# A change to a kernel

A Trainium2 kernel in raw Bass. Each change is traced through the code before it is run; then its result is given, and at the end why.

## The inputs

From the reference program:

~~~python
kernel_name = 'mk_dlrm_tower_d1_rec_r8_031a1e'
~~~

The reference program's inputs, by name, type and shape:

~~~text
dense_ctx: float32 [1024, 16]
ids: int32 [1024, 16]
tbl_0: float32 [1000, 256]
tbl_1: float32 [1250, 256]
tbl_2: float32 [1250, 256]
tbl_3: float32 [1000, 256]
tbl_4: float32 [1000, 256]
tbl_5: float32 [1000, 256]
tbl_6: float32 [1250, 256]
tbl_7: float32 [12500, 256]
tbl_8: float32 [1000, 256]
tbl_9: float32 [1250, 256]
tbl_10: float32 [12500, 256]
tbl_11: float32 [1250, 256]
tbl_12: float32 [12500, 256]
tbl_13: float32 [12500, 256]
tbl_14: float32 [12500, 256]
tbl_15: float32 [12500, 256]
W_top1: float32 [64, 512]
b_top1: float32 [512]
W_top2: float32 [512, 256]
b_top2: float32 [256]
W_top3: float32 [256, 1]
L0_rec_Ws: float32 [3, 16, 256]
L0_rec_bs: float32 [3, 16]
~~~

## The kernel

This version passes the check below.

~~~python
from contextlib import ExitStack
import concourse.bass as bass
from concourse import mybir
ALU = mybir.AluOpType
ACT = mybir.ActivationFunctionType
F32 = mybir.dt.float32
I32 = mybir.dt.int32
AX_X = mybir.AxisListType.X
P = 128
B = 1024
F = 16
E = 256
HALVES = E // P
FE = HALVES * P
TILES = B // P
STEPS = F // 2
LAYERS = 3
CTX = 16
H_IN = LAYERS * F + CTX
H1 = 512
H2 = 256
MAIN = [4 * j for j in range(STEPS)]
RING = sum(MAIN[:STEPS - 1])
SLOT = [sum(MAIN[:j]) if j < STEPS - 1 else MAIN[1] + MAIN[2] for j in range(STEPS)]
GROUP = 4
GROUP_SLOT = [SLOT[j] + GROUP * i for j in range(STEPS) for i in range(MAIN[j] // GROUP)]
ROUNDS = len(GROUP_SLOT) // 4
ROUND_STEP = [min(j for j in range(STEPS) if sum(MAIN[:j + 1]) >= 4 * GROUP * (r + 1)) for r in range(ROUNDS)]
DIAG_ROUND = ROUNDS - 2
ODD_ROUND = ROUNDS + 1
N_ROUND = ROUNDS + 2
BANKS = 5
BANK_OF_PRODUCTS = [(0, 0), (0, 1), (1, 0), (1, 1), (2, 0), (2, 1), (3, 1)]
BANK_ROUND = [1, 3, 6, 7, ODD_ROUND]
BANK_COLS = [GROUP * P] * 4 + [2 * P]
SUM_SLOTS = sum(BANK_COLS) // P
POOL_G_FIRST = [0] * STEPS
POOL_G = [0, 0, 1, 1, 2, 2, 3, 2]
POOL_G_LAST = [0, 1, 2, 3, 3, 4, 4, 4]
GATHERED_AT = [[], [], [0], [1, 2], [3], [4], [], [5, 6, 7]]
N_DVE = STEPS
N_POOL = sum(g > 0 for g in POOL_G)
XBANKS = 4
ACC_OF_BANK = [0, 1, 1, 0, 1]
ACC_OF_PT = 0
SETUP_STEPS = 10
SHARED = 6
def pool_features(t):
    if isinstance(t, int) and t in (0, TILES - 1):
        return POOL_G_LAST if t else POOL_G_FIRST
    return POOL_G
def pool_count(t, j):
    if isinstance(t, int) and t == 0:
        return 0
    return N_POOL * (t - 1) + sum(g > 0 for g in pool_features(t)[:j + 1])
def place(r):
    return r if r < DIAG_ROUND else r + 1
def rounds_of(slots):
    return [i // 4 for i, first in enumerate(GROUP_SLOT) if any(first <= s < first + GROUP for s in slots)]
def last_round(slots, before=ROUNDS):
    return place(max(r for r in rounds_of(slots) if r < before))
def build(nc, dense_ctx, ids, tables, W_top1, b_top1, W_top2, b_top2, W_top3, Ws, bs, out):
    with ExitStack() as ctx:
        def sb(name, shape, dt=F32):
            return ctx.enter_context(nc.sbuf_tensor(name, shape, dt))
        def ps(name, shape, dt=F32):
            return ctx.enter_context(nc.psum_tensor(name, shape, dt))
        def sem(name):
            return ctx.enter_context(nc.semaphore(name))
        idx = sb("idx", [P, 2, F], I32)
        rows = sb("rows", [P, F, E])
        xt = sb("xt", [P, 2, F, FE])
        prod = sb("prod", [P, RING, FE])
        diag = sb("diag", [P, F, FE])
        odd = sb("odd", [P, STEPS, FE])
        relu0 = sb("relu0", [P, SUM_SLOTS, P])
        pt = sb("pt", [P, GROUP * P])
        y = sb("y", [P, 2, F // 4, F // 2, 4 * F])
        h = sb("h", [P, 2, P])
        ident = sb("ident", [P, P])
        fold = sb("fold", [P, 2 * F])
        z0_part = sb("z0_part", [P, P])
        second = sb("second", [P, 1])
        w_rows = sb("w_rows", [LAYERS * F, E])
        w0 = sb("w0", [P, HALVES, 2, 2 * F])
        w0_half = sb("w0_half", [P, HALVES, 2 * F])
        w12 = sb("w12", [P, HALVES, 2 * F])
        bias_all = sb("bias_all", [P, LAYERS * F])
        bias_masked = sb("bias_masked", [P, F])
        bias0 = sb("bias0", [P, 1])
        bias0_2nd = sb("bias0_2nd", [P, 1])
        bias_bank = sb("bias_bank", [P, 3])
        vec_rows = sb("vec_rows", [8, P])
        vec = sb("vec", [P, 8])
        w1 = sb("w1", [H_IN, H1])
        w2 = sb("w2", [P, H1 // P, H2])
        h_t = sb("h_t", [H_IN, P])
        hid1 = sb("hid1", [P, H1 // P, P])
        hid2 = sb("hid2", [P, H2 // P, P])
        score = sb("score", [1, B])
        x_ps = [ps(f"x_ps{i}", [P, 2, FE]) for i in range(XBANKS)]
        acc = [ps(f"acc{i}", [P, GROUP * P]) for i in range(2)]
        p_ps = ps("p_ps", [P, F // 4, 2, F, 4])
        mlp = ps("mlp", [P, H1])
        late_banks = [bank[:, :, :].rearrange("p f e -> p (f e)") for bank in x_ps[1:4]]
        idx_loaded = [sem(f"idx_loaded{i}") for i in range(2)]
        ctx_loaded = [sem(f"ctx_loaded{i}") for i in range(2)]
        weights_loaded = sem("weights_loaded")
        rows_landed = [sem(f"rows_landed{j}") for j in range(STEPS)]
        zeroed = sem("zeroed")
        ident_ready = sem("ident_ready")
        setup_turned = sem("setup_turned")
        setup_copied = sem("setup_copied")
        setup_step = sem("setup_step")
        turned = sem("turned")
        copied = sem("copied")
        squared = sem("squared")
        dve_mult = sem("dve_mult")
        pool_mult = sem("pool_mult")
        odd_mult = sem("odd_mult")
        rounds_done = sem("rounds_done")
        projected = sem("projected")
        relued = sem("relued")
        pt_copied = sem("pt_copied")
        z0_summed = sem("z0_summed")
        z0_copied = sem("z0_copied")
        z0_folded = sem("z0_folded")
        z0_ready = sem("z0_ready")
        p_ready = sem("p_ready")
        y_ready = sem("y_ready")
        y_summed = sem("y_summed")
        y_shared = sem("y_shared")
        h_turned = sem("h_turned")
        h_copied = sem("h_copied")
        hid1_ready = sem("hid1_ready")
        hid1_relued = sem("hid1_relued")
        hid2_ready = sem("hid2_ready")
        hid2_relued = sem("hid2_relued")
        zero_ready = sem("zero_ready")
        score_ready = sem("score_ready")
        score_copied = sem("score_copied")
        out_written = sem("out_written")
        ids_t = ids.rearrange("(t p) f -> t p f", p=P)
        ctx_t = dense_ctx.rearrange("(t p) c -> t p c", p=P)
        def need(eng, semaphore, value):
            if not isinstance(value, int) or value > 0:
                eng.wait_ge(semaphore, value)
        def over_tiles(eng, tile):
            for t in range(3):
                tile(t, t % 2)
            with eng.Fori(0, (TILES - 4) // 2) as pair:
                tile(2 * pair + 3, 1)
                tile(2 * pair + 4, 0)
            tile(TILES - 1, (TILES - 1) % 2)
        def loads(t, parity):
            return 8 * (t - parity) + 16
        def scaled(t, layer, half, i):
            if is_last(t):
                return 4 * t + 3 * (layer - 1) + (3 if half else 2 if i >= F // 4 else 1)
            return 4 * t + 2 * (layer - 1) + half + 1
        def slots_of(j, features, others):
            return [SLOT[j] + 2 * j * f + g for f in features for g in others]
        def free_slots(eng, t, j, slots):
            if j == STEPS - 1:
                eng.wait_ge(rounds_done, N_ROUND * t + last_round(slots, before=ROUNDS - 2) + 1)
            elif not is_first(t):
                eng.wait_ge(rounds_done, N_ROUND * (t - 1) + last_round(slots) + 1)
        def is_first(t):
            return isinstance(t, int) and t == 0
        def is_last(t):
            return isinstance(t, int) and t == TILES - 1
        def exists(t):
            return not isinstance(t, int) or 0 <= t < TILES
        def mlp_bank(t):
            if isinstance(t, int) and t >= TILES - 3:
                return late_banks[t - (TILES - 3)]
            return mlp
        def tower(t, c):
            if is_last(t):
                return (late_banks[2], late_banks[0], acc[0], acc[1])[c][:, 0:P]
            return mlp_bank(t)[:, c * P:(c + 1) * P]
        def chunks(t, n, c):
            return n * t + (c + 1 if is_last(t) else n)
        block = ctx.enter_context(nc.Block())
        @block.sync
        def _(sp):
            sp.dma_start(idx[:, 0, :], ids_t[0]).then_inc(idx_loaded[0], 16)
            sp.dma_start(idx[:, 1, :], ids_t[1]).then_inc(idx_loaded[1], 16)
            sp.dma_start(w_rows[:, :], Ws.rearrange("l o e -> (l o) e")).then_inc(weights_loaded, 16)
            sp.dma_start(vec_rows[0:4, :], b_top1.rearrange("(c p) -> c p", p=P)).then_inc(weights_loaded, 16)
            sp.dma_start(vec_rows[4:6, :], b_top2.rearrange("(c p) -> c p", p=P)).then_inc(weights_loaded, 16)
            sp.dma_start(vec_rows[6:8, :], W_top3.rearrange("(c p) o -> c (p o)", p=P)).then_inc(weights_loaded, 16)
            sp.dma_start(bias_all[:, :], bs.rearrange("l o -> (l o)").partition_broadcast(P)).then_inc(weights_loaded, 16)
            sp.dma_start(w1[:, :], W_top1).then_inc(weights_loaded, 16)
            sp.dma_start(w2[:, :, :], W_top2.rearrange("(c p) n -> p c n", p=P)).then_inc(weights_loaded, 16)
            sp.dma_start(h[:, 0, LAYERS * F:H_IN], ctx_t[0]).then_inc(ctx_loaded[0], 16)
            sp.dma_start(h[:, 1, LAYERS * F:H_IN], ctx_t[1]).then_inc(ctx_loaded[1], 16)
            def load_idx(t, parity):
                sp.wait_ge(turned, STEPS * (t - 1))
                sp.dma_start(idx[:, parity, :], ids_t[t]).then_inc(idx_loaded[parity], 16)
            def load_ctx(t, parity):
                sp.wait_ge(h_turned, t - 1)
                sp.dma_start(h[:, parity, LAYERS * F:H_IN], ctx_t[t]).then_inc(ctx_loaded[parity], 16)
            load_idx(2, 0)
            load_idx(3, 1)
            with sp.Fori(0, TILES // 2 - 2) as pair:
                for parity in range(2):
                    load_idx(2 * pair + 4 + parity, parity)
                    load_ctx(2 * pair + 2 + parity, parity)
            load_ctx(TILES - 2, 0)
            load_ctx(TILES - 1, 1)
            sp.wait_ge(score_copied, TILES)
            sp.dma_start(out.rearrange("b o -> o b"), score[:, :]).then_inc(out_written, 16)
            sp.wait_ge(out_written, 16)
        @block.gpsimd
        def _(pool):
            pool.memset(ident[:, :], 0.0).then_inc(zeroed, 1)
            pool.wait_ge(zeroed, 1)
            pool.affine_select(out=ident[:, :], in_=ident[:, :], compare_op=ALU.not_equal, fill=1.0,
                               base=0, pattern=[[-1, P]], channel_multiplier=1).then_inc(ident_ready, 1)
            def gather(parity, j):
                for f in (2 * j, 2 * j + 1):
                    pool.indirect_dma_start(
                        out=rows[:, f, :], out_offset=None, in_=tables[f],
                        in_offset=bass.IndirectOffsetOnAxis(ap=idx[:, parity, f:f + 1], axis=0),
                    ).then_inc(rows_landed[j], 16)
            def multiply(t, parity, j):
                pool.wait_ge(copied, STEPS * t + j + 1)
                n = pool_features(t)[j]
                free_slots(pool, t, j, slots_of(j, (0, 1), range(n)))
                new_x = xt[:, parity, 2 * j:2 * j + 2, :]
                old_x = xt[:, parity, 0:n, :]
                out_ = prod[:, SLOT[j]:SLOT[j] + MAIN[j], :].rearrange("p (f g) e -> p f g e", f=2)[:, :, 0:n, :]
                if n == 1:
                    pool.tensor_tensor(out_[:, :, 0, :], old_x.to_broadcast([P, 2, FE]), new_x,
                                       ALU.mult).then_inc(pool_mult, 1)
                else:
                    pool.tensor_tensor(out_, old_x.unsqueeze(1).to_broadcast([P, 2, n, FE]),
                                       new_x.unsqueeze(2).to_broadcast([P, 2, n, FE]),
                                       ALU.mult).then_inc(pool_mult, 1)
            def multiply_odd(t, parity):
                pool.wait_ge(copied, STEPS * t + STEPS)
                need(pool, rounds_done, N_ROUND * t)
                by_pair = xt[:, parity, :, :].rearrange("p (j two) e -> p j two e", two=2)
                pool.tensor_tensor(odd[:, :, :], by_pair[:, :, 0, :], by_pair[:, :, 1, :],
                                   ALU.mult).then_inc(odd_mult, 1)
            def tile(t, parity):
                for j in range(STEPS):
                    if j == 2 and exists(t + 1):
                        pool.wait_ge(idx_loaded[1 - parity], loads(t + 1, 1 - parity))
                    if pool_features(t)[j]:
                        multiply(t, parity, j)
                    if j == STEPS - 1 and not is_first(t):
                        multiply_odd(t, parity)
                    if exists(t + 1):
                        for g in GATHERED_AT[j]:
                            if is_first(t):
                                pool.wait_ge(turned, g + 1)
                            gather(1 - parity, g)
                if is_first(t):
                    multiply_odd(t, parity)
            pool.wait_ge(idx_loaded[0], 16)
            for j in range(STEPS):
                gather(0, j)
            over_tiles(pool, tile)
        @block.scalar
        def _(act):
            act.wait_ge(setup_step, 2)
            act.wait_ge(setup_turned, 1)
            for half in range(HALVES):
                turned_w = mlp[:, half * 64:half * 64 + LAYERS * F]
                act.copy(w0[:, half, 0, 0:F], turned_w[:, 0:F])
                act.copy(w0[:, half, 1, F:2 * F], turned_w[:, 0:F])
                act.mul(w0_half[:, half, 0:F], turned_w[:, 0:F], 0.5)
                act.copy(w12[:, half, :], turned_w[:, F:3 * F])
            act.copy(vec[:, :], mlp[:, P:P + 8]).then_inc(setup_copied, 1)
            def features(t, parity, j):
                act.wait_ge(turned, STEPS * t + j + 1)
                if j == 0 and exists(t - 2):
                    act.wait_ge(projected, t - 1)
                    act.wait_ge(odd_mult, t - 1)
                act.copy(xt[:, parity, 2 * j:2 * j + 2, :], x_ps[j % XBANKS][:, :, :]).then_inc(copied, 1)
            def squares(t, parity, q):
                if q == 0:
                    need(act, rounds_done, N_ROUND * (t - 1) + DIAG_ROUND + 1 if exists(t - 1) else 0)
                act.wait_ge(copied, STEPS * t + 2 * q + 2)
                act.activation(diag[:, 4 * q:4 * q + 4, :], xt[:, parity, 4 * q:4 * q + 4, :],
                               ACT.Square).then_inc(squared, 1)
            def relu_bank(t, k):
                act.wait_ge(rounds_done, N_ROUND * t + BANK_ROUND[k] + 1)
                if k == 0 and exists(t - 1):
                    act.wait_ge(z0_summed, t)
                n = BANK_COLS[k] // P
                act.activation(relu0[:, GROUP * k:GROUP * k + n, :].rearrange("p n b -> p (n b)"),
                               acc[ACC_OF_BANK[k]][:, 0:BANK_COLS[k]], ACT.Relu,
                               bias=bias_bank[:, max(k - 2, 0):max(k - 2, 0) + 1], scale=2.0).then_inc(relued, 1)
            def copy_pt(t):
                act.wait_ge(projected, t + 1)
                need(act, p_ready, t)
                act.copy(pt[:, :], acc[ACC_OF_PT][:, :]).then_inc(pt_copied, 1)
            def copy_z0_part(t):
                act.wait_ge(z0_summed, t + 1)
                act.copy(z0_part[:, :], mlp[:, 0:P]).then_inc(z0_copied, 1)
            def copy_z0(t, parity):
                act.wait_ge(z0_folded, t + 1)
                act.wait_ge(ctx_loaded[parity], loads(t, parity))
                act.copy(h[:, parity, 0:F], mlp[:, 0:F]).then_inc(z0_ready, 1)
            def sum_layer(t, parity, layer, half, outputs=F // 2):
                for i in range(outputs):
                    if i == 0 or is_last(t) and half == 0 and i == F // 4:
                        act.wait_ge(y_ready, scaled(t, layer, half, i))
                    o = layer * F + half * (F // 2) + i
                    last = act.activation(y[:, half, :, i, :], y[:, half, :, i, :], ACT.Relu,
                                          bias=bias_all[:, o:o + 1], accum_out=h[:, parity, o:o + 1])
                last.then_inc(y_summed, 1)
            def copy_h(t):
                act.wait_ge(h_turned, t + 1)
                act.copy(h_t[:, :], tower(t, 0)[0:H_IN, :]).then_inc(h_copied, 1)
            def relu_hid1(t):
                for c in range(H1 // P):
                    act.wait_ge(hid1_ready, chunks(t, H1 // P, c))
                    act.activation(hid1[:, c, :], tower(t, c), ACT.Relu,
                                   bias=vec[:, c:c + 1]).then_inc(hid1_relued, 1)
            def relu_hid2(t):
                for c in range(H2 // P):
                    act.wait_ge(hid2_ready, chunks(t, H2 // P, c))
                    act.activation(hid2[:, c, :], tower(t, c), ACT.Relu,
                                   bias=vec[:, 4 + c:5 + c]).then_inc(hid2_relued, 1)
            def copy_score(t):
                act.wait_ge(score_ready, t + 1)
                act.copy(score[:, bass.ts(t, P)], tower(t, 2)[0:1, :]).then_inc(score_copied, 1)
            def tile(t, parity):
                one, two, three = exists(t - 1), exists(t - 2), exists(t - 3)
                other = 1 - parity
                features(t, parity, 3)
                features(t, parity, 4)
                if three:
                    copy_h(t - 3)
                if one:
                    relu_bank(t - 1, 2)
                if two:
                    sum_layer(t - 2, parity, 1, 1)
                features(t, parity, 5)
                if three:
                    relu_hid1(t - 3)
                if one:
                    relu_bank(t - 1, 3)
                features(t, parity, 6)
                if one:
                    relu_bank(t - 1, 4)
                features(t, parity, 7)
                if three:
                    relu_hid2(t - 3)
                squares(t, parity, 0)
                if three:
                    copy_score(t - 3)
                if two:
                    sum_layer(t - 2, parity, 2, 0)
                if exists(t + 1):
                    features(t + 1, other, 0)
                squares(t, parity, 1)
                if one:
                    copy_z0_part(t - 1)
                relu_bank(t, 0)
                if two:
                    sum_layer(t - 2, parity, 2, 1)
                if one:
                    copy_z0(t - 1, other)
                if exists(t + 1):
                    features(t + 1, other, 1)
                copy_pt(t)
                squares(t, parity, 2)
                if exists(t + 1):
                    features(t + 1, other, 2)
                relu_bank(t, 1)
                squares(t, parity, 3)
                if one:
                    sum_layer(t - 1, other, 1, 0)
            def finish(t, parity):
                other = 1 - parity
                relu_bank(t, 2)
                sum_layer(t - 1, other, 1, 1, F // 2 - SHARED)
                copy_h(t - 2)
                relu_bank(t, 3)
                relu_bank(t, 4)
                relu_hid1(t - 2)
                sum_layer(t - 1, other, 2, 0)
                sum_layer(t - 1, other, 2, 1, F // 2 - SHARED)
                relu_hid2(t - 2)
                copy_h(t - 1)
                sum_layer(t, parity, 1, 0)
                sum_layer(t, parity, 1, 1, F // 2 - SHARED)
                copy_score(t - 2)
                relu_hid1(t - 1)
                sum_layer(t, parity, 2, 0)
                relu_hid2(t - 1)
                sum_layer(t, parity, 2, 1, F // 2 - SHARED)
                copy_score(t - 1)
                copy_h(t)
                relu_hid1(t)
                relu_hid2(t)
                copy_score(t)
            for j in range(3):
                features(0, 0, j)
            act.wait_ge(setup_step, SETUP_STEPS)
            over_tiles(act, tile)
            finish(TILES - 1, (TILES - 1) % 2)
        @block.vector
        def _(dve):
            dve.memset(w0[:, :, :, :], 0.0).then_inc(setup_step, 1)
            dve.memset(w0_half[:, :, :], 0.0).then_inc(setup_step, 1)
            dve.memset(h[:, :, H_IN:P], 0.0)
            dve.memset(fold[:, F:2 * F], 0.0)
            steps = [2]
            def link(instruction):
                instruction.then_inc(setup_step, 1)
                steps[0] += 1
                dve.wait_ge(setup_step, steps[0])
            dve.wait_ge(ident_ready, 1)
            dve.wait_ge(weights_loaded, 16 * 7)
            link(dve.tensor_reduce(fold[:, 0:F], ident[:, :].rearrange("p (k o) -> p o k", o=F), AX_X, ALU.add))
            link(dve.tensor_reduce(second[:, :], ident[:, :].rearrange("p (k o) -> p k o", o=2 * F)[:, :, F:2 * F],
                                   mybir.AxisListType.XY, ALU.add))
            link(dve.tensor_tensor(bias_masked[:, :], fold[:, 0:F], bias_all[:, 0:F], ALU.mult))
            link(dve.tensor_reduce(bias0[:, :], bias_masked[:, :], AX_X, ALU.add))
            link(dve.tensor_tensor(bias0_2nd[:, :], bias0[:, :], second[:, :], ALU.mult))
            link(dve.tensor_scalar(bias_bank[:, 0:1], bias0[:, :], 2.0, None, ALU.mult))
            link(dve.tensor_tensor(bias_bank[:, 1:2], bias0[:, :], bias0_2nd[:, :], ALU.add))
            link(dve.scalar_tensor_tensor(out=bias_bank[:, 2:3], in0=bias0_2nd[:, :], scalar=-2.0,
                                          in1=bias_bank[:, 0:1], op0=ALU.mult, op1=ALU.add))
            assert steps[0] == SETUP_STEPS
            def multiply(t, parity, j, feature=None):
                dve.wait_ge(copied, STEPS * t + j + 1)
                g0, g1 = pool_features(t)[j], 2 * j
                free_slots(dve, t, j, slots_of(j, (0, 1) if feature is None else (feature,), range(g0, g1)))
                n = g1 - g0
                out_ = prod[:, SLOT[j]:SLOT[j] + MAIN[j], :].rearrange("p (f g) e -> p f g e", f=2)[:, :, g0:g1, :]
                if feature is None:
                    a = xt[:, parity, g0:g1, :].unsqueeze(1).to_broadcast([P, 2, n, FE])
                    b = x_ps[j % XBANKS][:, :, :].unsqueeze(2).to_broadcast([P, 2, n, FE])
                    dve.tensor_tensor(out_, a, b, ALU.mult).then_inc(dve_mult, 1)
                else:
                    b = x_ps[j % XBANKS][:, feature:feature + 1, :].to_broadcast([P, n, FE])
                    dve.tensor_tensor(out_[:, feature, :, :], xt[:, parity, g0:g1, :], b, ALU.mult).then_inc(dve_mult, 1)
            def copy_z0_part(t):
                dve.wait_ge(z0_summed, t + 1)
                dve.tensor_copy(z0_part[:, :], mlp[:, 0:P]).then_inc(z0_copied, 1)
            def copy_z0(t, parity):
                dve.wait_ge(z0_folded, t + 1)
                dve.wait_ge(ctx_loaded[parity], loads(t, parity))
                dve.tensor_copy(h[:, parity, 0:F], mlp[:, 0:F]).then_inc(z0_ready, 1)
            def scale_layer(t, parity, layer, half):
                if layer == 1 and half == 0:
                    dve.wait_ge(z0_ready, t + 1)
                    dve.wait_ge(p_ready, t + 1)
                if layer == 1:
                    need(dve, y_summed, 4 * t - 1 + half if exists(t - 1) else 0)
                    if half == 1 and is_last(t):
                        dve.wait_ge(y_shared, 2)
                if layer == 2 and half == 0:
                    dve.wait_ge(y_summed, 4 * t + 2)
                    if isinstance(t, int) and t >= TILES - 2:
                        dve.wait_ge(y_shared, 2 * (t - (TILES - 2)) + 1)
                n = F // 4 if is_last(t) and half == 0 else F // 2
                for i in range(0, F // 2, n):
                    o = half * (F // 2) + i
                    a = p_ps[:, :, layer - 1, o:o + n, :].rearrange("p c o i -> p c (o i)")
                    b = h[:, parity, (layer - 1) * F:layer * F]
                    dve.tensor_tensor(y[:, half, :, i:i + n, :].rearrange("p c o (i g) -> p c (o i) g", g=F),
                                      a.unsqueeze(3).to_broadcast([P, F // 4, n * 4, F]),
                                      b.unsqueeze(1).unsqueeze(1).to_broadcast([P, F // 4, n * 4, F]),
                                      ALU.mult).then_inc(y_ready, 1)
            def share_layer(t, parity, layer):
                dve.wait_ge(zero_ready, 1)
                dve.wait_ge(y_ready, scaled(t, layer, 1, F // 2))
                for i in range(F // 2 - SHARED, F // 2):
                    o = layer * F + F // 2 + i
                    last = dve.scalar_tensor_tensor(out=y[:, 1, :, i, :], in0=y[:, 1, :, i, :],
                                                    scalar=bias_all[:, o:o + 1],
                                                    in1=zero.unsqueeze(1).to_broadcast([P, F // 4, 4 * F]),
                                                    op0=ALU.add, op1=ALU.max, accum_out=h[:, parity, o:o + 1])
                last.then_inc(y_shared, 1)
            def tile(t, parity):
                one, two = exists(t - 1), exists(t - 2)
                other = 1 - parity
                if two:
                    scale_layer(t - 2, parity, 1, 1)
                multiply(t, parity, 1)
                multiply(t, parity, 2)
                multiply(t, parity, 3)
                if two:
                    scale_layer(t - 2, parity, 2, 0)
                multiply(t, parity, 4)
                if two:
                    scale_layer(t - 2, parity, 2, 1)
                multiply(t, parity, 5)
                multiply(t, parity, 6)
                if is_last(t):
                    multiply(t, parity, 7, 0)
                if one:
                    scale_layer(t - 1, other, 1, 0)
                if not is_last(t):
                    multiply(t, parity, 7, 0)
                multiply(t, parity, 7, 1)
            def finish(t, parity):
                other = 1 - parity
                dve.memset(zero, 0.0).then_inc(zero_ready, 1)
                scale_layer(t - 1, other, 1, 1)
                share_layer(t - 1, other, 1)
                scale_layer(t - 1, other, 2, 0)
                copy_z0_part(t)
                scale_layer(t - 1, other, 2, 1)
                copy_z0(t, parity)
                share_layer(t - 1, other, 2)
                scale_layer(t, parity, 1, 0)
                scale_layer(t, parity, 1, 1)
                share_layer(t, parity, 1)
                scale_layer(t, parity, 2, 0)
                scale_layer(t, parity, 2, 1)
                share_layer(t, parity, 2)
            zero = x_ps[0][:, 0, 0:1]
            over_tiles(dve, tile)
            finish(TILES - 1, (TILES - 1) % 2)
        @block.tensor
        def _(pe):
            pe.wait_ge(weights_loaded, 16 * 7)
            pe.wait_ge(ident_ready, 1)
            for half in range(HALVES):
                pe.transpose(mlp[:, half * 64:half * 64 + LAYERS * F], w_rows[:, half * P:(half + 1) * P],
                             ident[0:LAYERS * F, 0:LAYERS * F])
            pe.transpose(mlp[:, P:P + 8], vec_rows[:, :], ident[0:8, 0:8]).then_inc(setup_turned, 1)
            def turn(t, j):
                pe.wait_ge(rows_landed[j], 32 * t + 32)
                if j >= XBANKS or exists(t - 1):
                    before = t if j >= XBANKS else t - 1
                    jb = (j - XBANKS) % STEPS
                    pe.wait_ge(copied, STEPS * before + jb + 1)
                    if jb > 0:
                        pe.wait_ge(dve_mult, N_DVE * before + (jb if jb < STEPS - 1 else N_DVE))
                for f in range(2):
                    for half in range(HALVES):
                        last = pe.transpose(x_ps[j % XBANKS][:, f, half * P:(half + 1) * P],
                                            rows[:, 2 * j + f, half * P:(half + 1) * P], ident[:, :])
                last.then_inc(turned, 1)
            def bank_free(t, k):
                if k == 0:
                    need(pe, relued, BANKS * (t - 1) + 4 if exists(t - 1) else 0)
                elif k == 1:
                    need(pe, relued, BANKS * t)
                elif k == 2:
                    pe.wait_ge(relued, BANKS * t + 2)
                elif k == 3:
                    pe.wait_ge(pt_copied, t + 1)
                elif k == 4:
                    pe.wait_ge(relued, BANKS * t + 3)
            def contract(t, k, second_half, groups, weights, cols):
                for half in range(HALVES):
                    for c in range(4):
                        last = pe.matmul(acc[ACC_OF_BANK[k]][32 * c:32 * c + 32, 0:cols], weights[:, half, :],
                                         groups[c][:, :, half * P:(half + 1) * P],
                                         start=(not second_half and half == 0),
                                         stop=((second_half or k == BANKS - 1) and half == HALVES - 1),
                                         tile_position=(0, 32 * c))
                last.then_inc(rounds_done, 1)
            def product_round(t, r):
                j = ROUND_STEP[r]
                bank, second_half = BANK_OF_PRODUCTS[r]
                pe.wait_ge(dve_mult, N_DVE * t + (N_DVE if r == ROUNDS - 1 else j))
                need(pe, pool_mult, pool_count(t, j))
                if not second_half:
                    bank_free(t, bank)
                groups = [prod[:, GROUP_SLOT[4 * r + c]:GROUP_SLOT[4 * r + c] + GROUP, :] for c in range(4)]
                contract(t, bank, second_half, groups, w0[:, :, second_half, :], GROUP * P)
            def diag_round(t):
                pe.wait_ge(squared, 4 * t + 4)
                bank_free(t, 3)
                contract(t, 3, 0, [diag[:, 4 * c:4 * c + 4, :] for c in range(4)], w0_half, GROUP * P)
            def odd_round(t):
                pe.wait_ge(odd_mult, t + 1)
                bank_free(t, 4)
                contract(t, 4, 0, [odd[:, 2 * c:2 * c + 2, :] for c in range(4)], w0[:, :, 0, :], 2 * P)
            def project(t, parity):
                pe.wait_ge(copied, STEPS * t + STEPS)
                pe.wait_ge(relued, BANKS * t + 1)
                for half in range(HALVES):
                    for c in range(4):
                        last = pe.matmul(acc[ACC_OF_PT][32 * c:32 * c + 32, :], w12[:, half, :],
                                         xt[:, parity, 4 * c:4 * c + 4, half * P:(half + 1) * P],
                                         start=(half == 0), stop=(half == HALVES - 1), tile_position=(0, 32 * c))
                last.then_inc(projected, 1)
            def turn_pt(t):
                pe.wait_ge(pt_copied, t + 1)
                need(pe, y_ready, 4 * t)
                for i in range(4):
                    last = pe.transpose(p_ps[:, :, :, :, i].rearrange("p c l o -> p (c l o)"),
                                        pt[:, i * P:(i + 1) * P], ident[:, :])
                last.then_inc(p_ready, 1)
            def sum_z0(t):
                pe.wait_ge(relued, BANKS * (t + 1))
                if exists(t - 2):
                    pe.wait_ge(score_copied, t - 2 if is_last(t) else t - 1)
                for n in range(SUM_SLOTS):
                    c = n % 4
                    last = pe.matmul(mlp[32 * c:32 * c + 32, 0:P], fold[:, :], relu0[:, n, :],
                                     start=(n < 4), stop=(n >= SUM_SLOTS - 4), tile_position=(0, 32 * c))
                last.then_inc(z0_summed, 1)
            def fold_z0(t):
                pe.wait_ge(z0_copied, t + 1)
                pe.matmul(mlp[:, 0:F], z0_part[:, :], fold[:, 0:F], start=True, stop=True).then_inc(z0_folded, 1)
            def turn_h(t, parity, newest):
                pe.wait_ge(ctx_loaded[parity], loads(t, parity))
                pe.wait_ge(y_summed, 4 * t + 4)
                if isinstance(t, int) and t >= TILES - 2:
                    pe.wait_ge(y_shared, 2 * (t - (TILES - 2)) + 2)
                if mlp_bank(t) is mlp:
                    pe.wait_ge(z0_ready, newest + 1)
                pe.transpose(tower(t, 0), h[:, parity, :], ident[:, :]).then_inc(h_turned, 1)
            def top1(t):
                pe.wait_ge(h_copied, t + 1)
                for c in range(H1 // P):
                    pe.matmul(tower(t, c), w1[:, c * P:(c + 1) * P], h_t[:, :],
                              start=True, stop=True).then_inc(hid1_ready, 1)
            def top2(t):
                for m in range(H2 // P):
                    for c in range(H1 // P):
                        if m == 0:
                            pe.wait_ge(hid1_relued, chunks(t, H1 // P, c))
                        last = pe.matmul(tower(t, m), w2[:, c, m * P:(m + 1) * P], hid1[:, c, :],
                                         start=(c == 0), stop=(c == H1 // P - 1))
                    last.then_inc(hid2_ready, 1)
            def top3(t):
                for c in range(H2 // P):
                    pe.wait_ge(hid2_relued, chunks(t, H2 // P, c))
                    last = pe.matmul(tower(t, 2)[0:1, :], vec[:, 6 + c:7 + c], hid2[:, c, :],
                                     start=(c == 0), stop=(c == H2 // P - 1))
                last.then_inc(score_ready, 1)
            def tile(t, parity):
                one, two, three = exists(t - 1), exists(t - 2), exists(t - 3)
                turn(t, 3)
                turn(t, 4)
                if one:
                    product_round(t - 1, 6)
                turn(t, 5)
                if three:
                    top1(t - 3)
                turn(t, 6)
                if one:
                    odd_round(t - 1)
                if three:
                    top2(t - 3)
                turn(t, 7)
                product_round(t, 0)
                if three:
                    top3(t - 3)
                if exists(t + 1):
                    turn(t + 1, 0)
                if one:
                    sum_z0(t - 1)
                product_round(t, 1)
                if one:
                    turn_pt(t - 1)
                product_round(t, 2)
                if one:
                    fold_z0(t - 1)
                if exists(t + 1):
                    turn(t + 1, 1)
                project(t, parity)
                if exists(t + 1):
                    turn(t + 1, 2)
                product_round(t, 3)
                product_round(t, 4)
                if two and not is_last(t):
                    turn_h(t - 2, parity, t - 1)
                diag_round(t)
                if not is_last(t):
                    product_round(t, 5)
            def finish(t, parity):
                product_round(t, 5)
                product_round(t, 6)
                turn_h(t - 2, parity, t - 1)
                odd_round(t)
                top1(t - 2)
                sum_z0(t)
                top2(t - 2)
                fold_z0(t)
                turn_pt(t)
                top3(t - 2)
                turn_h(t - 1, 1 - parity, t)
                top1(t - 1)
                top2(t - 1)
                top3(t - 1)
                turn_h(t, parity, t)
                top1(t)
                top2(t)
                top3(t)
            for j in range(3):
                turn(0, j)
            pe.wait_ge(setup_copied, 1)
            pe.wait_ge(setup_step, SETUP_STEPS)
            over_tiles(pe, tile)
            finish(TILES - 1, (TILES - 1) % 2)
_TABLES = [f"tbl_{f}" for f in range(F)]
_INS = ["dense_ctx", "ids", *_TABLES, "W_top1", "b_top1", "W_top2", "b_top2", "W_top3", "L0_rec_Ws", "L0_rec_bs"]
def kernel(**inputs):
    import numpy as np
    import concourse.bacc as bacc
    from concourse.bass_utils import run_bass_kernel_spmd
    nc = bacc.Bacc("TRN2", target_bir_lowering=False, num_devices=1)
    arrays, args = {}, {}
    for name in _INS:
        a = np.ascontiguousarray(inputs[name])
        arrays[f"in_{name}"] = a
        args[name] = nc.dram_tensor(f"in_{name}", a.shape, mybir.dt.from_np(a.dtype), kind="ExternalInput").ap()
    out = nc.dram_tensor("out", (B, 1), F32, kind="ExternalOutput").ap()
    build(nc, args["dense_ctx"], args["ids"], [args[n] for n in _TABLES], args["W_top1"], args["b_top1"],
          args["W_top2"], args["b_top2"], args["W_top3"], args["L0_rec_Ws"], args["L0_rec_bs"], out)
    r = run_bass_kernel_spmd(nc, [arrays], core_ids=[0])
    return r.results[0]["out"]
~~~

## The check

Each version is built for the chip and then run in the instruction-level simulator with its race detector on. The run must end, and the outputs must be finite and agree with the reference within bounds. A version can fail by a data race, a semaphore race, a deadlock, NaN or inf, wrong values, a read of memory that it has not written, or a refusal by the build. The simulator fills memory that was never written with NaN and refuses most reads of bytes that still belong to an earlier tile.

## Change 1, to the kernel above

~~~diff
--- before.py
+++ after.py
@@ -45,6 +45,7 @@
 ACC_OF_PT = 0
 SETUP_STEPS = 10
 SHARED = 6
+ACT_G = 6
 def pool_features(t):
     if isinstance(t, int) and t in (0, TILES - 1):
         return POOL_G_LAST if t else POOL_G_FIRST
@@ -76,6 +77,7 @@
         relu0 = sb("relu0", [P, SUM_SLOTS, P])
         pt = sb("pt", [P, GROUP * P])
         y = sb("y", [P, 2, F // 4, F // 2, 4 * F])
+        p_sb = sb("p_sb", [P, F // 4, 2, F, 4])
         h = sb("h", [P, 2, P])
         ident = sb("ident", [P, P])
         fold = sb("fold", [P, 2 * F])
@@ -127,6 +129,8 @@
         z0_folded = sem("z0_folded")
         z0_ready = sem("z0_ready")
         p_ready = sem("p_ready")
+        p_copied = sem("p_copied")
+        y_begun = sem("y_begun")
         y_ready = sem("y_ready")
         y_summed = sem("y_summed")
         y_shared = sem("y_shared")
@@ -265,15 +269,16 @@
             over_tiles(pool, tile)
         @block.scalar
         def _(act):
-            act.wait_ge(setup_step, 2)
-            act.wait_ge(setup_turned, 1)
-            for half in range(HALVES):
-                turned_w = mlp[:, half * 64:half * 64 + LAYERS * F]
-                act.copy(w0[:, half, 0, 0:F], turned_w[:, 0:F])
-                act.copy(w0[:, half, 1, F:2 * F], turned_w[:, 0:F])
-                act.mul(w0_half[:, half, 0:F], turned_w[:, 0:F], 0.5)
-                act.copy(w12[:, half, :], turned_w[:, F:3 * F])
-            act.copy(vec[:, :], mlp[:, P:P + 8]).then_inc(setup_copied, 1)
+            def copy_weights():
+                act.wait_ge(setup_step, 2)
+                act.wait_ge(setup_turned, 1)
+                for half in range(HALVES):
+                    turned_w = mlp[:, half * 64:half * 64 + LAYERS * F]
+                    act.copy(w0[:, half, 0, 0:F], turned_w[:, 0:F])
+                    act.copy(w0[:, half, 1, F:2 * F], turned_w[:, 0:F])
+                    act.mul(w0_half[:, half, 0:F], turned_w[:, 0:F], 0.5)
+                    act.copy(w12[:, half, :], turned_w[:, F:3 * F])
+                act.copy(vec[:, :], mlp[:, P:P + 8]).then_inc(setup_copied, 1)
             def features(t, parity, j):
                 act.wait_ge(turned, STEPS * t + j + 1)
                 if j == 0 and exists(t - 2):
@@ -305,7 +310,25 @@
                 act.wait_ge(z0_folded, t + 1)
                 act.wait_ge(ctx_loaded[parity], loads(t, parity))
                 act.copy(h[:, parity, 0:F], mlp[:, 0:F]).then_inc(z0_ready, 1)
+            def copy_p(t):
+                act.wait_ge(p_ready, t + 1)
+                act.copy(p_sb[:, :, :, :, :], p_ps[:, :, :, :, :]).then_inc(p_copied, 1)
+            def begin_layer(t, parity, layer):
+                if layer == 1:
+                    act.wait_ge(z0_ready, t + 1)
+                    act.wait_ge(p_copied, t + 1)
+                else:
+                    act.wait_ge(y_summed, 4 * t + 2)
+                    if isinstance(t, int) and t >= TILES - 2:
+                        act.wait_ge(y_shared, 2 * (t - (TILES - 2)) + 1)
+                a = p_sb[:, :, layer - 1, :, :].rearrange("p c (h o) i -> p h c (o i)", h=2)
+                by_g = y[:, :, :, :, :].rearrange("p h c o (i g) -> p h c (o i) g", g=F)
+                for g in range(ACT_G):
+                    z_g = h[:, parity, (layer - 1) * F + g:(layer - 1) * F + g + 1]
+                    last = act.mul(by_g[:, :, :, :, g], a, z_g)
+                last.then_inc(y_begun, 1)
             def sum_layer(t, parity, layer, half, outputs=F // 2):
+                act.wait_ge(y_begun, 2 * t + layer)
                 for i in range(outputs):
                     if i == 0 or is_last(t) and half == 0 and i == F // 4:
                         act.wait_ge(y_ready, scaled(t, layer, half, i))
@@ -340,6 +363,7 @@
                     relu_bank(t - 1, 2)
                 if two:
                     sum_layer(t - 2, parity, 1, 1)
+                    begin_layer(t - 2, parity, 2)
                 features(t, parity, 5)
                 if three:
                     relu_hid1(t - 3)
@@ -366,9 +390,12 @@
                     sum_layer(t - 2, parity, 2, 1)
                 if one:
                     copy_z0(t - 1, other)
+                    copy_p(t - 1)
                 if exists(t + 1):
                     features(t + 1, other, 1)
                 copy_pt(t)
+                if one:
+                    begin_layer(t - 1, other, 1)
                 squares(t, parity, 2)
                 if exists(t + 1):
                     features(t + 1, other, 2)
@@ -383,13 +410,17 @@
                 copy_h(t - 2)
                 relu_bank(t, 3)
                 relu_bank(t, 4)
+                begin_layer(t - 1, other, 2)
                 relu_hid1(t - 2)
                 sum_layer(t - 1, other, 2, 0)
                 sum_layer(t - 1, other, 2, 1, F // 2 - SHARED)
                 relu_hid2(t - 2)
                 copy_h(t - 1)
+                copy_p(t)
+                begin_layer(t, parity, 1)
                 sum_layer(t, parity, 1, 0)
                 sum_layer(t, parity, 1, 1, F // 2 - SHARED)
+                begin_layer(t, parity, 2)
                 copy_score(t - 2)
                 relu_hid1(t - 1)
                 sum_layer(t, parity, 2, 0)
@@ -402,6 +433,7 @@
                 copy_score(t)
             for j in range(3):
                 features(0, 0, j)
+            copy_weights()
             act.wait_ge(setup_step, SETUP_STEPS)
             over_tiles(act, tile)
             finish(TILES - 1, (TILES - 1) % 2)
@@ -452,7 +484,7 @@
             def scale_layer(t, parity, layer, half):
                 if layer == 1 and half == 0:
                     dve.wait_ge(z0_ready, t + 1)
-                    dve.wait_ge(p_ready, t + 1)
+                    dve.wait_ge(p_copied, t + 1)
                 if layer == 1:
                     need(dve, y_summed, 4 * t - 1 + half if exists(t - 1) else 0)
                     if half == 1 and is_last(t):
@@ -465,13 +497,14 @@
                 for i in range(0, F // 2, n):
                     o = half * (F // 2) + i
                     a = p_ps[:, :, layer - 1, o:o + n, :].rearrange("p c o i -> p c (o i)")
-                    b = h[:, parity, (layer - 1) * F:layer * F]
-                    dve.tensor_tensor(y[:, half, :, i:i + n, :].rearrange("p c o (i g) -> p c (o i) g", g=F),
-                                      a.unsqueeze(3).to_broadcast([P, F // 4, n * 4, F]),
-                                      b.unsqueeze(1).unsqueeze(1).to_broadcast([P, F // 4, n * 4, F]),
+                    b = h[:, parity, (layer - 1) * F + ACT_G:layer * F]
+                    out_ = y[:, half, :, i:i + n, :].rearrange("p c o (i g) -> p c (o i) g", g=F)[:, :, :, ACT_G:F]
+                    dve.tensor_tensor(out_, a.unsqueeze(3).to_broadcast([P, F // 4, n * 4, F - ACT_G]),
+                                      b.unsqueeze(1).unsqueeze(1).to_broadcast([P, F // 4, n * 4, F - ACT_G]),
                                       ALU.mult).then_inc(y_ready, 1)
             def share_layer(t, parity, layer):
                 dve.wait_ge(zero_ready, 1)
+                dve.wait_ge(y_begun, 2 * t + layer)
                 dve.wait_ge(y_ready, scaled(t, layer, 1, F // 2))
                 for i in range(F // 2 - SHARED, F // 2):
                     o = layer * F + F // 2 + i
@@ -523,12 +556,12 @@
             finish(TILES - 1, (TILES - 1) % 2)
         @block.tensor
         def _(pe):
-            pe.wait_ge(weights_loaded, 16 * 7)
-            pe.wait_ge(ident_ready, 1)
-            for half in range(HALVES):
-                pe.transpose(mlp[:, half * 64:half * 64 + LAYERS * F], w_rows[:, half * P:(half + 1) * P],
-                             ident[0:LAYERS * F, 0:LAYERS * F])
-            pe.transpose(mlp[:, P:P + 8], vec_rows[:, :], ident[0:8, 0:8]).then_inc(setup_turned, 1)
+            def turn_weights():
+                pe.wait_ge(weights_loaded, 16 * 7)
+                for half in range(HALVES):
+                    pe.transpose(mlp[:, half * 64:half * 64 + LAYERS * F], w_rows[:, half * P:(half + 1) * P],
+                                 ident[0:LAYERS * F, 0:LAYERS * F])
+                pe.transpose(mlp[:, P:P + 8], vec_rows[:, :], ident[0:8, 0:8]).then_inc(setup_turned, 1)
             def turn(t, j):
                 pe.wait_ge(rows_landed[j], 32 * t + 32)
                 if j >= XBANKS or exists(t - 1):
@@ -565,6 +598,9 @@
             def product_round(t, r):
                 j = ROUND_STEP[r]
                 bank, second_half = BANK_OF_PRODUCTS[r]
+                if is_first(t) and r == 0:
+                    pe.wait_ge(setup_copied, 1)
+                    pe.wait_ge(setup_step, SETUP_STEPS)
                 pe.wait_ge(dve_mult, N_DVE * t + (N_DVE if r == ROUNDS - 1 else j))
                 need(pe, pool_mult, pool_count(t, j))
                 if not second_half:
@@ -693,10 +729,10 @@
                 top1(t)
                 top2(t)
                 top3(t)
+            pe.wait_ge(ident_ready, 1)
             for j in range(3):
                 turn(0, j)
-            pe.wait_ge(setup_copied, 1)
-            pe.wait_ge(setup_step, SETUP_STEPS)
+            turn_weights()
             over_tiles(pe, tile)
             finish(TILES - 1, (TILES - 1) % 2)
 _TABLES = [f"tbl_{f}" for f in range(F)]
~~~

### Trace

1. The hunks in order.
- `ACT_G = 6`: the count of `g` columns of `y` that move to ScalarE.
- New SBUF tensor `p_sb` [128, 4, 2, 16, 4] fp32; new semaphores `p_copied`, `y_begun`.
- ScalarE setup copies wrapped in `copy_weights`, run after `features(0, 0, 0..2)`.
- New `copy_p` (`p_ps` to `p_sb`) and `begin_layer` (writes `y` columns g = 0..5, both halves); `sum_layer` waits `y_begun`; calls added in `tile` and `finish`.
- VectorE `scale_layer` waits `p_copied` in place of `p_ready` and writes g = 6..15; `share_layer` waits `y_begun`.
- TensorE setup wrapped in `turn_weights`, run after three turns; the waits on `setup_copied` and `setup_step` move into `product_round(0, 0)`.

2. Space. Bytes per partition: `rows` 16384, `xt` 32768, `prod` 84 slots × 1024 = 86016, `diag` 16384, `odd` 8192, `relu0` 18 × 512 = 9216, `pt` 2048, `y` 16384: 187392. `idx` 128, `h` 1024, `ident` 512, `fold` 128, `z0_part` 512, `w_rows` 1024, `w0` 512, `w0_half` 256, `w12` 256, the biases and `second` 280, `vec_rows` 512, `vec` 32: 5176. `w1` 2048, `w2` 4096, `h_t` 512, `hid1` 2048, `hid2` 1024, `score` 4096: 13824. Sum 206392; with `p_sb` 2048, 208440. The Trainium skill, "SBUF — State Buffer", gives about 208 KiB usable. About 4.5 KiB is left, so it fits. PSUM stays at 8 banks.

3. Setup order. `turn(0, 0..2)` needs `ident_ready`, kept in front, and `rows_landed`. `features(0, 0, j)` needs only `turned`. `turn_weights` raises `setup_turned`, which `copy_weights` waits for: no cycle. `turn(0, 3)` to `turn(0, 7)` touch no weights. `w0` is first read in `product_round(0, 0)`, behind `setup_copied >= 1`; `mlp` is next written in `sum_z0(0)`, later still.

4. Operands and layout. `a` is `p h c (o i)`, [128, 2, 4, 32], over `p_sb`; `by_g[:, :, :, :, g]` is [128, 2, 4, 32] with step 16. Three free dims each, fp32, and `z_g` a [128, 1] SBUF scale. Output o = 8h + o', as VectorE's `o = half * (F // 2) + i`. Columns 0..5 and 6..15 cover all 16 without overlap.

5. `p_ps` and its bank. `copy_p(t)` waits `p_ready >= t + 1`. `turn_pt(t + 1)` waits `y_ready >= 4t + 4`, which follows a `scale_layer(t, 1, 0)` that waited `p_copied >= t + 1`. Can ScalarE read the bank while VectorE does? VectorE's reads for tile t - 1 end before `turn_pt(t)`; its reads for tile t start after `p_copied`. `p_sb` is rewritten by `copy_p(t + 1)` after `p_ready >= t + 2`; that chain passes through `y_ready`, while the reader `begin_layer(t, 2)` is followed by `sum_layer`'s `y_begun >= 2t + 2` wait on the same engine before the copy. That wait closes it.

6. Counts of `y_begun`. Order on ScalarE: tile 1 `begin(0, 1)` = 1; tile 2 `begin(0, 2)` = 2, `begin(1, 1)` = 3; tile 7 `begin(5, 2)` = 12, `begin(6, 1)` = 13; `finish` 14, 15, 16. Each equals `2 * t + layer`.

7. Steady `begin_layer(t - 1, 1)` overwrites both halves of `y`, last written in place by `sum_layer(t - 2, 2, 1)` on ScalarE, which raises `y_summed` to 4(t - 2) + 4. Does ScalarE learn that this finished? It waits only `z0_ready >= t` and `p_copied >= t`, raised by `copy_z0` and `copy_p`, issued after that sum on the same engine. The Trainium skill, "PSUM — Partial Sum Buffer", calls the ScalarE queue strict FIFO, so their completion lies after the sum. This stays a minor risk only.

8. `finish`, layer 2 of tile 6. `begin_layer(6, 2)` waits `y_summed >= 26` and `y_shared >= 1`, raised by `share_layer(6, 1)`, which needs `y_begun >= 13`, done in tile 7. Cycle? ScalarE has already run `relu_bank(7, 4)`; besides `y_begun`, `share_layer(6, 1)` needs only `y_ready` and `zero_ready`. None.

9. `finish`, layer 1 of tile 7. `begin_layer(7, 1)` writes `by_g[:, :, :, :, g]`, half 1 included, outputs i = 0..7. The previous user of `y[:, 1, :, 2:8, :]` is VectorE's `share_layer(6, 2)`, which reads and writes it in place and raises `y_shared` to 2. In the passing code this is guarded by `if half == 1 and is_last(t): dve.wait_ge(y_shared, 2)`, on VectorE only. Does ScalarE know `y_shared >= 2` before `begin_layer(7, 1)`? Its own waits are `z0_ready >= 8` and `p_copied >= 8`. VectorE's `copy_z0(7)` raises `z0_ready` to 8 before `share_layer(6, 2)` is issued, so that does not cover it.

10. Other paths into that point. ScalarE runs `copy_h(t - 1)` just before `copy_p(t)`: `act.wait_ge(h_turned, t + 1)` with t = 6, so `h_turned >= 7`. `h_turned` counts: tiles 2..6 turn h for 0..4 (5), `finish` turns 5 (6), then 6 (7). `turn_h(6, ...)` holds `pe.wait_ge(y_shared, 2 * (6 - 6) + 2)`, that is `y_shared >= 2`, and `y_summed >= 28`, before its transpose increments `h_turned`. So `share_layer(6, 2)` and both layer-2 sums of tile 6 are complete before `begin_layer(7, 1)` issues. The suspicion of step 9 is closed through TensorE.

11. Deadlock there? `share_layer(6, 2)` needs `y_begun >= 14`, raised earlier on ScalarE. `copy_p(7)` needs `turn_pt(7)`, issued before `turn_h(6)`, needing `y_ready >= 28` from `scale_layer(6, 2, 1)`; that comes behind `copy_z0_part(7)`, which needs `sum_z0(7)` and `relued >= 40`, raised before `begin_layer(6, 2)`. `begin_layer(7, 2)` waits `y_summed >= 30` and `y_shared >= 3`; `share_layer(7, 1)` needs `y_begun >= 15`, already raised.

12. Steady loop cycles. Tile t: `begin(t - 2, 2)` waits ScalarE's own `y_summed`. `copy_p(t - 1)` needs `turn_pt(t - 1)`, which needs `y_ready >= 4(t - 1)` from `scale_layer(t - 2, 2, 1)`, dependent on `copied` up to j = 4 and `y_summed`, all earlier, and `product_round(t, 1)`, needing `dve_mult` through j ≤ 4 or so: `ROUND_STEP[1]` is 4. VectorE's `scale_layer(t - 1, 1, 0)` sits after `multiply(t, 7, ...)` only in the last tile; otherwise before `multiply(t, 7, 0)`, waiting `p_copied >= t`. ScalarE reaches `copy_p` after `copy_z0(t - 1)`, which VectorE already needed; `turn_pt` precedes `fold_z0` on TensorE, so `p_ready` is raised by then. `features(t + 1, 0)` needs `dve_mult` to j = 4 only.

13. VectorE's writes of columns 6..15 against ScalarE's sums keep their `y_summed` waits. Its writes and `begin_layer`'s interleave in `y` on disjoint elements; a detector that compares whole ranges would flag this, and the Trainium skill does not say how it compares.

14. No certain fault was found. The riskiest new access is `begin_layer(7, 1)` over half 1 of `y`, closed by `copy_h(6)`'s wait on `h_turned >= 7` behind `y_shared >= 2`. Remaining possible faults: the same-engine overwrite of step 7 and the interleaved columns of step 13, both data races. The forecast is a pass.

Verdict before the run: it passes the check (chance of passing: 70 in 100).

### Result

The version passed the check.

## Why change 1 passed

A near version failed with a data race:

~~~text
PsumBankConflict: PSUM bank conflict (core 0): Activation READ(p_ps) and the earlier DVE READ(p_ps) both use PSUM bank 6, partitions 0-31, and nothing orders them: the earlier instruction is DVE instruction #30 and engine Activation is only synchronized with DVE instructions through #25.
Prior Instruction I-1591 : DVE TensorTensor out=[dt.float32@y_set+2054:[[4096, 128], [16, 128], [1, 10]]] in=[dt.float32@p_ps_set+32:[[512, 128], [128, 4], [1, 32], [0, 10]], dt.float32@h_set+6:[[256, 128], [0, 4], [0, 32], [1, 10]]] op=AluOpType.mult  update:S[y_ready]++1
[cut]
~~~

From that version to this one (the hunks that bear on the fault; one other is left out):

~~~diff
--- before.py
+++ after.py
@@ -78,4 +78,5 @@
         pt = sb("pt", [P, GROUP * P])
         y = sb("y", [P, 2, F // 4, F // 2, 4 * F])
+        p_sb = sb("p_sb", [P, F // 4, 2, F, 4])
         h = sb("h", [P, 2, P])
         ident = sb("ident", [P, P])
@@ -129,4 +130,5 @@
         z0_ready = sem("z0_ready")
         p_ready = sem("p_ready")
+        p_copied = sem("p_copied")
         y_begun = sem("y_begun")
         y_ready = sem("y_ready")
@@ -309,18 +311,20 @@
                 act.wait_ge(ctx_loaded[parity], loads(t, parity))
                 act.copy(h[:, parity, 0:F], mlp[:, 0:F]).then_inc(z0_ready, 1)
+            def copy_p(t):
+                act.wait_ge(p_ready, t + 1)
+                act.copy(p_sb[:, :, :, :, :], p_ps[:, :, :, :, :]).then_inc(p_copied, 1)
             def begin_layer(t, parity, layer):
                 if layer == 1:
                     act.wait_ge(z0_ready, t + 1)
-                    act.wait_ge(p_ready, t + 1)
+                    act.wait_ge(p_copied, t + 1)
                 else:
                     act.wait_ge(y_summed, 4 * t + 2)
                     if isinstance(t, int) and t >= TILES - 2:
                         act.wait_ge(y_shared, 2 * (t - (TILES - 2)) + 1)
+                a = p_sb[:, :, layer - 1, :, :].rearrange("p c (h o) i -> p h c (o i)", h=2)
+                by_g = y[:, :, :, :, :].rearrange("p h c o (i g) -> p h c (o i) g", g=F)
                 for g in range(ACT_G):
                     z_g = h[:, parity, (layer - 1) * F + g:(layer - 1) * F + g + 1]
-                    for half in range(2):
-                        a = p_ps[:, :, layer - 1, half * (F // 2):(half + 1) * (F // 2), :].rearrange("p c o i -> p c (o i)")
-                        out_ = y[:, half, :, :, :].rearrange("p c o (i g) -> p c (o i) g", g=F)[:, :, :, g]
-                        last = act.mul(out_, a, z_g)
+                    last = act.mul(by_g[:, :, :, :, g], a, z_g)
                 last.then_inc(y_begun, 1)
             def sum_layer(t, parity, layer, half, outputs=F // 2):
@@ -387,4 +391,5 @@
                 if one:
                     copy_z0(t - 1, other)
+                    copy_p(t - 1)
                 if exists(t + 1):
                     features(t + 1, other, 1)
@@ -412,4 +417,5 @@
                 relu_hid2(t - 2)
                 copy_h(t - 1)
+                copy_p(t)
                 begin_layer(t, parity, 1)
                 sum_layer(t, parity, 1, 0)
@@ -479,5 +485,5 @@
                 if layer == 1 and half == 0:
                     dve.wait_ge(z0_ready, t + 1)
-                    dve.wait_ge(p_ready, t + 1)
+                    dve.wait_ge(p_copied, t + 1)
                 if layer == 1:
                     need(dve, y_summed, 4 * t - 1 + half if exists(t - 1) else 0)
~~~

The weak place is the single PSUM bank of `p_ps`, now wanted by ScalarE and VectorE. The deciding rule is in the Trainium skill, "PSUM — Partial Sum Buffer": two engines on one bank and quadrant at once collide, read against read included. The message agrees.

In the near version `begin_layer` and `scale_layer` both read `p_ps`, each behind `p_ready >= t + 1`, which orders them after TensorE but not against each other. The prior instruction is a `scale_layer` multiply: 10 columns, `F - ACT_G`, at offset 2054 = 2048 + 6 of `y`, so half 1. The ScalarE read is likely an `act.mul` of `begin_layer`; its line is cut. The original kernel had the same VectorE read, safe there because no ScalarE instruction read `p_ps`.

Here `begin_layer` reads `p_sb`, and ScalarE touches the bank only in `copy_p`. `dve.wait_ge(p_copied, t + 1)` puts VectorE's reads of tile t after that copy. `need(pe, y_ready, 4 * t)` in `turn_pt`, then `act.wait_ge(p_ready, t + 1)`, put the copy after VectorE's four reads of tile t - 1. The pass is a simulator result; the chip was not run.

The trace in hindsight. Step 5 decided it, naming both orderings on the `p_ps` bank; step 10 closed the half 1 overwrite through `h_turned >= 7`.

Step 12 is right that `ROUND_STEP[1]` is 4: `MAIN` accumulates 0, 4, 12, 24, 40, round 0 needs 16 and round 1 needs 32, so `ROUND_STEP` starts 3, 4, and the value stands. Its loose words are "sits after `multiply(t, 7, ...)` only in the last tile": it precedes `multiply(t, parity, 7, 1)` in every tile and follows only feature 0 in the last.

Step 13 left the detector's comparison open. The run flagged neither those interleaved columns nor step 7's same-engine overwrite, which settles both for the simulator only.

To carry over. When part of an elementwise job moves to a second engine and its input lies in PSUM, check that the two engines' reads of that bank are ordered against each other in both directions, not only after the TensorE write.
